# A change to a kernel

A Trainium2 kernel in raw Bass. Each change is traced through the code before it is run; then its result is given, and at the end why.

## The inputs

From the reference program:

~~~python
kernel_name = 'mk_xattn_ffn_d4_seqx_r4_7d67ff'
~~~

The reference program's inputs, by name, type and shape:

~~~text
x: float32 [8, 256, 256]
ctx_1024: float32 [8, 256, 256]
mask_BxS2_bk0: bool [8, 256]
L0_xattn_rms_scale: float32 [256]
L0_xattn_q_w: float32 [4, 256, 64]
L0_xattn_kv_w: float32 [2, 1, 256, 64]
L0_xattn_out_w: float32 [4, 64, 256]
L0_ffn_Wg: float32 [256, 8]
L0_ffn_W1: float32 [8, 256, 512]
L0_ffn_b1: float32 [8, 512]
L0_ffn_W2: float32 [8, 512, 256]
L0_ffn_b2: float32 [8, 256]
L1_xattn_Wq: float32 [256, 256]
L1_xattn_bq: float32 [256]
L1_xattn_Wk: float32 [256, 256]
L1_xattn_bk: float32 [256]
L1_xattn_Wv: float32 [256, 256]
L1_xattn_bv: float32 [256]
L1_xattn_Wo: float32 [256, 256]
L1_xattn_bo: float32 [256]
L1_ffn_gate_W: float32 [256, 8]
L1_ffn_gate_b: float32 [8]
L1_ffn_W1: float32 [8, 256, 512]
L1_ffn_b1: float32 [8, 512]
L1_ffn_W2: float32 [8, 512, 256]
L1_ffn_b2: float32 [8, 256]
L1_ffn_ln_gamma: float32 [256]
L1_ffn_ln_beta: float32 [256]
L2_xattn_ig_kernel: float32 [768, 4]
L2_xattn_ig_bias: float32 [4]
L2_xattn_fg_kernel: float32 [768, 4]
L2_xattn_fg_bias: float32 [4]
L2_xattn_outnorm_weight: float32 [4, 64]
L2_ffn_W_r: float32 [256, 256]
L2_ffn_W_k: float32 [256, 256]
L2_ffn_W_v: float32 [256, 256]
L2_ffn_mu_r: float32 [256]
L2_ffn_mu_k: float32 [256]
L3_xattn_Wq: float32 [256, 256]
L3_xattn_bq: float32 [256]
L3_xattn_Wk: float32 [256, 256]
L3_xattn_bk: float32 [256]
L3_xattn_Wv: float32 [256, 256]
L3_xattn_bv: float32 [256]
L3_xattn_Wo: float32 [256, 256]
L3_xattn_bo: float32 [256]
L3_ffn_router_w: float32 [8, 256]
L3_ffn_router_b: float32 [8]
L3_ffn_W: float32 [8, 256, 512]
L3_ffn_V: float32 [8, 256, 512]
L3_ffn_W_out: float32 [8, 512, 256]
~~~

## The kernel

This version passes the check below. Parts that the changes do not touch are left out, as marked.

~~~python
from contextlib import ExitStack
import numpy as np
import concourse.bass as bass
from concourse import mybir
F32 = mybir.dt.float32
BF16 = mybir.dt.bfloat16
I32 = mybir.dt.int32
U32 = mybir.dt.uint32
U8 = mybir.dt.uint8
ALU = mybir.AluOpType
ACT = mybir.ActivationFunctionType
AX = mybir.AxisListType
P = 128
B, S, D = 8, 256, 256
TPB = S // P
NT = B * TPB
DC = D // P
LN_EPS = 1e-5
E, H = 8, 512
HC = H // P
R = 128
TILES = 2 * B * S // R + E
CAPACITY = 512
# ... lines 24 to 36 left out
def prime(eng, *sems):
    for sem in sems:
        eng.sem_inc(sem, PRIMED)
def semaphores(nc, ctx, name):
    made = []
    def clear():
        nc.clear_and_free_semaphores(made)
        nc.all_engine_barrier(sem_only=True)
    ctx.callback(clear)
    def sem(n):
        made.append(nc.alloc_semaphore(name + n))
        return made[-1]
    return sem
class Programs:
    def __init__(self, sync, gpsimd, scalar, vector, tensor):
        self.sync, self.gpsimd, self.scalar, self.vector, self.tensor = sync, gpsimd, scalar, vector, tensor
def in_one_block(nc, PS, rt, attend, experts):
# ... lines 54 to 57 left out
    with nc.Block() as block:
# ... lines 59 to 67 left out
        def _(act):
            of_attention()
            attend.scalar(act)
            of_experts()
            experts.scalar(act)
        @block.vector
        def _(vector):
            of_attention()
            attend.vector(vector)
            of_experts()
            experts.vector(vector)
        @block.tensor
        def _(pe):
            of_attention()
            attend.tensor(pe)
            of_experts()
            experts.tensor(pe)
class Chain:
    def __init__(self, eng, sem, base=0):
        self.eng, self.sem, self.base, self.n = eng, sem, base, 0
    def __call__(self, ins):
        self.n += 1
        ins.then_inc(self.sem, 1)
        self.eng.wait_ge(self.sem, self.base + self.n)
def bcast(ap, n):
    return ap.unsqueeze(2).to_broadcast([ap.shape[0], ap.shape[1], n])
def layer_norm_stats(vector, X, stats, moments, var_eps, stats_done, ready, eps=LN_EPS):
    for t in range(NT):
        vector.bn_stats(stats[:, t, :], X[:, t, :]).then_inc(stats_done, 1)
    for t in range(NT):
        vector.wait_ge(stats_done, t + 1)
        vector.bn_aggr(moments[:, t, :], stats[:, t, :]).then_inc(stats_done, 1)
    vector.wait_ge(stats_done, 2 * NT)
    vector.tensor_scalar(var_eps[:, :], moments[:, :, 1], eps, None, ALU.add).then_inc(ready, 1)
def layer_norm_root(pool, G, rstd, var_eps, var_ready, rstd_ready):
    pool.wait_ge(var_ready, 1)
    pool.tensor_tensor(rstd[:, :], var_eps[:, :], G.mhalf(NT), ALU.pow).then_inc(rstd_ready, 1)
def over_batches(eng, front, pair, pairs, finish):
    def body(b, q, before, after):
        for g in range(pairs):
            pair(b, q, g, before)
            if before is not None and g in finish:
                finish[g](before, 1 - q)
            if after is not None and g in front:
# ... lines 112 to 115 left out
    with eng.Fori(0, B // 2 - 1) as two:
# ... lines 117 to 119 left out
    body(B - 1, 1, B - 2, None)
    pair(B, 0, 0, B - 1)
    for piece in finish.values():
        piece(B - 1, 1)
# ... lines 124 to 130 stand in the diff
    BEHIND = 3
    LAST = PAIRS * B
    X, PS, name = G.X, G.PS, layer + "_"
    w, vec, w_landed = G.weights["w_" + layer], G.weights["v_" + layer], G.landed[layer]
    sb = lambda n, shape, dt=F32: ctx.enter_context(nc.sbuf_tensor(name + n, shape, dt))
    sem = lambda n: sems(name + n)
# ... lines 137 to 143 stand in the diff
    nmax = sb("nmax", [P, 2, TPB, P])
    vaug = sb("vaug", [P, 2, TPB, HEADS, VW])
    probT = took[:, 0:SLOTS, :, :]
    oT = sb("oT", [P, 4, S])
# ... lines 148 to 154 stand in the diff
    v_done, v_ready = sem("v_done"), sem("v_ready")
    s_done, max_ready = sem("s_done"), sem("max_ready")
    maxT_done, top_ready = sem("maxT_done"), sem("top_ready")
    t_done, prob_ready, pv_done = sem("t_done"), sem("prob_ready"), sem("pv_done")
# ... lines 159 to 161 left out
    bo_added, added = sem("bo_added"), sem("added")
# ... lines 163 to 165 left out
    ps_s, ps_t = [PS[2], PS[3]], [PS[4], PS[5]]
    def place(i):
        return i // 8, i // 4 % 2, 32 * (i % 4)
    def sync_program(sync):
# ... lines 170 to 181 stand in the diff
                    ins = pool.tensor_scalar(xn[:, i, :], X[:, t, :], moments[:, t, 0:1], rstd[:, t:t + 1],
                                             ALU.subtract, ALU.mult)
                ins.then_inc(xn_ready, 1)
                pool.wait_ge(xn_ready, b + 1)
                x = X[:, TPB * b:TPB * (b + 1), :]
                pool.tensor_tensor(x, x, bo.unsqueeze(1).to_broadcast([P, TPB, D]), ALU.add).then_inc(bo_added, 1)
            if b >= 4:
                rt.root(pool, b - 4)
                rt.normalize(pool, b - 4)
            if b >= 5:
                rt.scatter(pool, b - 5)
    def scalar_program(act):
        act.wait_ge(w_landed, 16 * 2)
        act.mul(nbq[:, :], bq, -0.25)
        act.mul(q_scale[:, 0:1], G.const("even16"), -0.25)
        act.mul(q_scale[:, 1:2], G.const("odd16"), -0.25).then_inc(nbq_ready, 1)
        act.wait_ge(nbq_ready, 1)
        def keys(b):
            act.wait_ge(k_done, b + 1)
            after(act, t_done, HEADS * (b - 1))
            for p, rows in enumerate(("even16", "odd16")):
                for c in range(DC):
                    ins = act.activation(k[:, b % 2, p, c, :], ps_q[:, c * S:(c + 1) * S], ACT.Identity,
                                         bias=bk[:, DC * p + c:DC * p + c + 1], scale=G.const(rows))
# ... lines 206 to 235 left out
        for u in range(LAST + PAIRS):
# ... lines 237 to 248 left out
            if s == 4 and b >= 2:
                rt.turned(act, b - 2)
            if s == 6 and b:
                enc_turned(b - 1)
# ... lines 253 to 265 stand in the diff
        def values(b):
            vector.wait_ge(v_done, b + 1)
            after(vector, pv_done, 4 * (b - 1))
# ... lines 269 to 296 left out
        def add(b):
# ... lines 298 to 300 left out
            vector.tensor_tensor(x, ps_q[:, :].rearrange("p (k d) -> p k d", d=D), x, ALU.add).then_inc(added, 1)
        rt.begin(vector)
        values(0)
        for u in range(LAST + PAIRS):
            b, s = divmod(u, PAIRS)
            if s == 0 and b >= 2:
                vector.wait_ge(added, b - 1)
                rt.moments_of(vector, b - 2)
            if u < LAST:
                maximum(2 * u)
            if u % 2 == 0 and 0 <= (u - 2) // 2 < 4 * B:
# ... lines 312 to 317 stand in the diff
                rt.choose(vector, b - 2)
            if s == 5:
                if b + 1 < B:
# ... lines 321 to 326 left out
        vector.wait_ge(added, B)
    def tensor_program(pe):
# ... lines 329 to 342 left out
        def project_k(b):
            pe.wait_ge(ctx_landed[b % 2], 16 * (b // 2 + 1))
            after(pe, q_ready, b + 1 if b else 0)
            project(1, ctxT[:, b % 2, :, :]).then_inc(k_done, 1)
# ... lines 347 to 350 left out
        def project_q(b):
            pe.wait_ge(xnT_ready, b + 1)
            if b:
                after(pe, added, b - 2)
# ... lines 355 to 358 left out
        def project_v(b):
# ... lines 360 to 363 left out
            for i in range(TPB):
                for c in range(DC):
                    ins = pe.matmul(to[:, i * D:(i + 1) * D], ctxT[:, b % 2, c, i * P:(i + 1) * P], w[:, 2, c, :],
# ... lines 367 to 439 left out
        def count_chosen(b):
            pe.wait_ge(k_ready, min(b + 5, B))
            after(pe, added, b + 2)
# ... lines 443 to 447 left out
        def route(b):
            pe.wait_ge(v_ready, min(b + 4, B))
            after(pe, added, b + 1)
# ... lines 451 to 457 left out
        for u in range(LAST + PAIRS):
# ... lines 459 to 480 left out
                if b >= 2:
                    route(b - 2)
                turn_enc(b - 1)
# ... lines 484 to 498 stand in the diff
TOKENS = B * S
ROW = D + 8
TOK, TO, SHARE = D, D + 1, D + 2
LATER = 2 * ROW
class Dispatch:
    def __init__(self, nc, G, ctx, sems, name, layer, joint, capacity=None):
        sb = lambda n, shape, dt=F32: ctx.enter_context(nc.sbuf_tensor(name + n, shape, dt))
        sem = lambda n: sems(name + n)
        self.G, self.joint, self.capacity = G, joint, capacity
        self.W = 1 if joint else 2
        self.w, self.bias = G.weights["w_" + layer], G.weights["b_" + layer]
        self.w_landed = G.landed[layer]
        self.stats, self.moments = sb("stats", [P, NT, 6]), sb("moments", [P, NT, 2])
        self.var_eps, self.rstd = sb("var_eps", [P, NT]), sb("rstd", [P, NT])
        self.xT = sb("xT", [P, 2, DC, S])
        self.logits, self.best = sb("logits", [P, 2, TPB, E]), sb("best", [P, NT, 8])
        self.best_at = sb("best_at", [P, NT, 8], U32)
        self.expert = sb("expert", [P, NT, 2])
        self.chosen = sb("chosen", [P, 2, TPB, 3, E], BF16)
        self.before, self.ones = sb("before", [P, P], BF16), sb("ones", [P, P], BF16)
        self.rank = sb("rank", [P, TPB, self.W, E])
        self.picked = sb("picked", [P, TPB, 2, E])
        self.src = sb("src", [P, NT, ROW])
        self.running = sb("running", [P, self.W, E])
        self.slot = sb("slot", [P, NT, 2])
        self.slots = sb("slots", [P, NT, 2], U32)
        self.tiles, self.tiles_i = sb("tiles", [P, self.W, E]), sb("tiles_i", [P, self.W, E], I32)
        self.first = sb("first", [P, self.W, E])
        self.bounds = sb("bounds", [P, self.W, 3, E], I32)
        self.chain_s, self.ran = sem("chain"), 0
        self.moments_ready, self.rstd_ready, self.xn_ready = sem("moments_ready"), sem("rstd_ready"), sem("xn_ready")
        self.xT_done, self.xT_ready, self.logits_done = sem("xT_done"), sem("xT_ready"), sem("logits_done")
        self.chosen_ready, self.counted, self.placed = sem("chosen_ready"), sem("counted"), sem("placed")
        self.weight, self.total = sb("weight", [P, 2, TPB, E]), sb("total", [P, TPB])
        self.shifted, self.weighed = sem("shifted"), sem("weighed")
        self.logits_read, self.counts_read = sem("logits_read"), sem("counts_read")
        self.scattered, self.ends_ready, self.bounds_ready = sem("scattered"), sem("ends_ready"), sem("bounds_ready")
        self.padded = [[sem(f"padded{n}{e}_") for e in range(E)] for n in range(self.W)]
# ... lines 537 to 545 left out
        vector.tensor_copy(self.before[:, :], self.G.const("before"))
# ... lines 547 to 550 left out
    def moments_of(self, vector, b):
# ... lines 552 to 557 left out
        pair = slice(TPB * b, TPB * (b + 1))
        vector.tensor_scalar(self.var_eps[:, pair], self.moments[:, pair, 1], LN_EPS, None,
                             ALU.add).then_inc(self.moments_ready, 1)
    def root(self, pool, b):
        pair = slice(TPB * b, TPB * (b + 1))
        pool.wait_ge(self.moments_ready, b + 1)
        pool.tensor_tensor(self.rstd[:, pair], self.var_eps[:, pair], self.G.mhalf(TPB), ALU.pow).then_inc(self.rstd_ready, 1)
    def normalize(self, eng, b):
        eng.wait_ge(self.rstd_ready, b + 1)
        for t in (TPB * b, TPB * b + 1):
            ins = eng.tensor_scalar(self.src[:, t, 0:D], self.G.X[:, t, :], self.moments[:, t, 0:1],
                                       self.rstd[:, t:t + 1], ALU.subtract, ALU.mult)
        ins.then_inc(self.xn_ready, 1)
# ... lines 571 to 598 left out
    def choose(self, vector, b):
        pair, q = slice(TPB * b, TPB * (b + 1)), b % 2
# ... lines 601 to 630 left out
        before, ones = self.before[:, :], self.ones[:, :]
# ... lines 632 to 638 left out
    def place(self, vector, b):
        pair, q = slice(TPB * b, TPB * (b + 1)), b % 2
# ... lines 641 to 653 left out
        if self.joint:
            vector.tensor_copy(self.src[:, pair, TO:TO + 1], self.expert[:, pair, 0:1])
        else:
            second = self.slot[:, pair, 1:2]
            vector.tensor_scalar(self.src[:, pair, TO:TO + 1], second, 2.0, 1.0, ALU.mult, ALU.add)
# ... lines 659 to 662 left out
            vector.tensor_tensor(self.src[:, pair, SHARE:SHARE + 2], self.weight[:, q, :, 0:2], bcast(self.total[:, :], 2), ALU.mult)
        vector.tensor_copy(self.slots[:, pair, :], self.slot[:, pair, :]).then_inc(self.placed, 1)
    def scatter(self, pool, b):
        pool.wait_ge(self.placed, b + 1)
        for t in (TPB * b, TPB * b + 1):
            for k in range(2):
                rows = self.G.rows[0 if self.joint or k == 0 else 1]
                pool.indirect_dma_start(rows[:, :], bass.IndirectOffsetOnAxis(self.slots[:, t, k:k + 1], 0),
# ... lines 671 to 674 left out
    def rows(self, n):
        rows = self.G.rows[n]
        return rows.rearrange("(n k) d -> n (k d)", k=2) if n else rows
    def bound(self, vector):
        chain = lambda ins: self.chain(vector, ins)
        region = self.G.const("region").unsqueeze(1).to_broadcast([P, self.W, E])
        tiles, first = self.tiles[:, :, :], self.first[:, :, :]
        vector.wait_ge(self.counts_read, B)
        vector.tensor_copy(self.bounds[:, :, 2, :], self.running[:, :, :]).then_inc(self.ends_ready, 1)
        chain(vector.tensor_tensor(tiles, self.running[:, :, :], region, ALU.subtract))
        if self.capacity:
            chain(vector.tensor_scalar(tiles, tiles, float(self.capacity), None, ALU.min))
        chain(vector.tensor_scalar(tiles, tiles, float(R - 1), 1.0 / R, ALU.add, ALU.mult))
        chain(vector.tensor_scalar(self.tiles_i[:, :, :], tiles, -0.498, None, ALU.add))
        chain(vector.tensor_scalar(tiles, self.tiles_i[:, :, :], 1.0, None, ALU.max))
        for k in range(self.W):
            ins = vector.tensor_tensor_scan(self.first[:, k, :], self.G.const("ones")[:, 0:E], self.tiles[:, k, :], 0.0,
# ... lines 692 to 694 left out
        chain(vector.tensor_tensor(first, first, tiles, ALU.subtract))
        chain(vector.scalar_tensor_tensor(out=tiles, in0=region, scalar=1.0 / R, in1=first, op0=ALU.mult, op1=ALU.subtract))
        vector.tensor_copy(self.bounds[:, :, 1, :], tiles).then_inc(self.bounds_ready, 1)
    def pad(self, eng, n, pads, experts):
        for e in experts:
            at = eng.value_load(self.bounds[0:1, n, 2, e:e + 1], min_val=0, max_val=SPARE - R)
            eng.dma_start(self.rows(n)[bass.ds(at, R), :], pads[e % 2][:, :]).then_inc(self.padded[n][e], 16)
class Pass:
    def __init__(self, sem, p):
        s = lambda n: sem(f"{n}{p}_")
        self.x_landed, self.xT_done, self.xT_ready = s("x_landed"), s("xT_done"), s("xT_ready")
        self.h_done, self.hT_ready = s("h_done"), [s("hT0_ready"), s("hT1_ready")]
        self.gate_ready, self.gated = s("gate_ready"), s("gated")
# ... lines 708 to 714 stand in the diff
    HALVES = ((0, 1), (2, 3))
    X, PS = G.X, G.PS
    sb = lambda m, shape, dt=F32: ctx.enter_context(nc.sbuf_tensor(name + m, shape, dt))
    sem = lambda n: sems(name + n)
    up = [[sb(f"up{q}{i}", [P, DC, H]) for i in range(UP)] for q in range(WB)]
# ... lines 720 to 731 stand in the diff
    biases_landed, affine_landed = sem("biases_landed"), sem("affine_landed")
    weights_landed = [sem(f"weights{q}_landed") for q in range(WB)]
    shifted, weight_ready, share_s = sem("shifted"), sem("weight_ready"), sem("shares")
    took_landed = [sem(f"took{t}_landed") for t in range(NT)]
    added, stats_done = [sem("first_added"), sem("both_added")], sem("stats_done")
# ... lines 737 to 744 left out
    def ends_of(eng, p):
        return [eng.value_load(rt.bounds[0:1, p, 0, e:e + 1], min_val=0, max_val=TILES) for e in range(E)]
# ... lines 747 to 750 left out
    def rows_of(eng, p, e):
        start = eng.value_load(rt.bounds[0:1, p, 1, e:e + 1], min_val=0, max_val=E * CAP_TILES)
        return lambda j: rt.rows(p)[bass.ds(((j + start).with_bounds(min_val=0, max_val=E * CAP_TILES - 1)) * R, R), :]
    def all_stored(eng, at, count):
        pairs = (count + 1) >> 1
        for k in range(2):
            eng.wait_ge(at.stored[k], 16 * (k + 1) + 16 * pairs)
            eng.sem_inc(went_on, 1)
    def gain(pool, b):
        pair = slice(TPB * b, TPB * (b + 1))
        pool.wait_ge(scaled, b + 1)
# ... lines 762 to 768 stand in the diff
                    continue
                if k == 0:
                    vector.wait_ge(took_landed[t], 16)
                else:
# ... lines 773 to 784 stand in the diff
            vector.wait_ge(z_root, b + 1)
            for t in (TPB * b, TPB * b + 1):
                ins = vector.tensor_scalar(took[:, t, 1, :], took[:, t, 0, :], z_moments[:, t, 0:1], z_rstd[:, t:t + 1],
                                           ALU.subtract, ALU.mult)
            ins.then_inc(scaled, 1)
        def add(b):
# ... lines 791 to 793 left out
            vector.tensor_tensor(x, x, took[:, TPB * b:TPB * (b + 1), 1, :], ALU.add)
        for b in range(B):
            pair = slice(TPB * b, TPB * (b + 1))
            for t in (TPB * b, TPB * b + 1):
                vector.wait_ge(took_landed[t], 16)
                ins = vector.bn_stats(z_stats[:, t, :], took[:, t, 0, :])
            ins.then_inc(stats_done, 1)
            if b >= 2:
                add(b - 2)
            vector.wait_ge(stats_done, 2 * b + 1)
            for t in (TPB * b, TPB * b + 1):
                ins = vector.bn_aggr(z_moments[:, t, :], z_stats[:, t, :])
            ins.then_inc(stats_done, 1)
            vector.wait_ge(stats_done, 2 * b + 2)
            vector.tensor_scalar(z_var[:, pair], z_moments[:, pair, 1], LN_EPS, None, ALU.add).then_inc(z_ready, 1)
# ... lines 809 to 813 left out
    def sync_program(sync):
        for n in range(WB - 1):
            load(sync, n)
        if biases is not None:
            sync.dma_start(b1[:, :, :].rearrange("p e c -> p (e c)"), biases[0]).then_inc(biases_landed, 16)
            sync.dma_start(b2[:, :, :].rearrange("p e d -> p (e d)"), biases[1]).then_inc(biases_landed, 16)
        if BOOST:
            sync.dma_start(gamma_beta[:, :, :].rearrange("p i d -> p (i d)"), affine).then_inc(affine_landed, 16)
# ... lines 822 to 824 left out
        for p, at in enumerate(passes):
# ... lines 826 to 832 left out
            def tiles(e, lo, hi):
                sync.wait_ge(rt.padded[p][e], 16)
                rows = rows_of(sync, p, e) if e else first
                with sync.Fori(lo, hi) as j:
                    sync.wait_ge(at.xT_ready, PRIMED + j)
                    sync.dma_start(xt[:, 0:width[p]], rows(j)).then_inc(at.x_landed, 16)
            count = each_expert(ends, tiles)
# ... lines 840 to 846 stand in the diff
            sync.dma_start(took[:, t, :, :].rearrange("p k d -> p (k d)"),
                           G.yout[2 * P * t:2 * P * (t + 1), :].rearrange("(p k) d -> p (k d)", k=2)).then_inc(took_landed[t], 16)
        if out_rows is not None:
            for b in range(B):
                pair = slice(TPB * b, TPB * (b + 1))
                sync.wait_ge(added[1], TPB * (b + 1))
                sync.dma_start(out_rows[:, pair, :], X[:, pair, :]).then_inc(out_stored, 16)
            sync.wait_ge(out_stored, 16 * B)
        sync.wait_ge(passes[-1].x_landed, PRIMED + 16 * count + 16)
        sync.sem_inc(went_on, 1)
    def gpsimd_program(pool):
        for p, at in enumerate(passes):
            for i, k in enumerate((0, 1, 1)):
                at_row = 2 * TOKENS + (3 + 3 * p + i) * R
                pool.dma_start(G.yout[at_row:at_row + R, :], X[:, 0, :]).then_inc(at.stored[k], 16)
        rt.root(pool, B - 1)
# ... lines 863 to 869 left out
        for p, at in enumerate(passes):
            away, width = (G.rows[1], ROW) if BOOST and p == 0 else (G.yout, D)
# ... lines 872 to 878 left out
            with pool.Fori(0, (count + 1) >> 1) as j:
                for k in range(2):
                    pool.wait_ge(at.y_ready, PRIMED + 2 * j + k + 1)
                    pool.sem_inc(went_on, 1)
                    if k:
                        pool.wait_ge(at.stored[1], 32 + 16 * j)
                        pool.sem_inc(went_on, 1)
                    pool.indirect_dma_start(away[:, :], bass.IndirectOffsetOnAxis(to[:, k:k + 1], 0),
                                            (z if p else y)[:, k, 0:width], None).then_inc(at.stored[k], 16)
        if BOOST:
            for b in range(B):
                pair = slice(TPB * b, TPB * (b + 1))
                pool.wait_ge(z_ready, b + 1)
                pool.tensor_tensor(z_rstd[:, pair], z_var[:, pair], G.mhalf(TPB), ALU.pow).then_inc(z_root, 1)
# ... lines 893 to 895 left out
    def load(eng, n):
        q, e = n % WB, n % E
        for i in reversed(range(UP)):
            eng.dma_start(up[q][i][:, :, :], weights[i][e].rearrange("(c p) n -> p c n", p=P)).then_inc(weights_landed[q], 16)
        eng.dma_start(down[q][:, :, :], weights[UP][e].rearrange("(c p) n -> p c n", p=P)).then_inc(weights_landed[q], 16)
# ... lines 901 to 937 left out
    def vector_program(vector):
        def lay_pads():
            lo, _ = CONST["pads"]
            trash, none, beside = (G.consts[:, lo + k:lo + k + 1] for k in range(3))
            tiles = [pad for of in pads for pad in of]
# ... lines 943 to 984 left out
        for p, at in enumerate(passes):
# ... lines 986 to 1008 left out
            def expert(e, lo, hi):
                with vector.Fori(lo, hi) as j:
                    if GLU:
# ... lines 1012 to 1014 left out
                        vector.tensor_tensor(flat(hT), ps_h[1][:, :], flat(gate), ALU.mult).then_inc(at.gated, 1)
                        vector.wait_ge(at.gated, PRIMED + j + 1)
                        vector.wait_ge(at.h_done, PRIMED + 2 * j + 2)
                        for i, (m, _) in enumerate(HALVES):
                            part = flat(hT)[:, m * R:(m + 2) * R]
                            vector.tensor_tensor(part, ps_h[0][:, m * R:(m + 2) * R], part, ALU.mult).then_inc(at.hT_ready[i], 1)
                    else:
# ... lines 1022 to 1024 left out
                        for m in HALVES[1]:
                            ins = vector.tensor_scalar(hT[:, m, :], ps_h[1][:, (m - 2) * R:(m - 1) * R],
# ... lines 1027 to 1042 left out
                    if GLU:
                        vector.tensor_copy(out_to(y), ps_y[:, 0:D]).then_inc(at.y_ready, 1)
                    elif p:
                        vector.tensor_tensor(y2[:, :], ps_y[:, 0:D], b2[:, e, :], ALU.add).then_inc(at.summed, 1)
                        vector.wait_ge(at.summed, PRIMED + j + 1)
# ... lines 1048 to 1051 left out
                    else:
                        vector.tensor_tensor(out_to(y), ps_y[:, 0:D], b2[:, e, :], ALU.add).then_inc(at.y_ready, 1)
            count = each_expert(ends, expert)
            vector.wait_ge(at.y_ready, PRIMED + count)
# ... lines 1056 to 1062 stand in the diff
        rt.count(pe, B - 2)
        rt.turn(pe, B - 1)
        rt.route(pe, B - 1)
        rt.count(pe, B - 1)
        pe.wait_ge(rt.bounds_ready, 1)
        for p, at in enumerate(passes):
            prime(pe, at.xT_done, at.h_done, at.y_done)
            ends = ends_of(pe, p)
            def transposes(j):
                pe.wait_ge(at.x_landed, PRIMED + 16 * j + 16)
                pe.wait_ge(at.xT_ready, PRIMED + j)
                for c in range(DC):
                    to = ps_t[:, c * R:(c + 1) * R]
# ... lines 1076 to 1082 left out
            def expert(e, lo, hi):
# ... lines 1084 to 1086 left out
                with pe.Fori(lo, hi) as j:
                    pe.wait_ge(at.xT_ready, PRIMED + j + 1)
                    for i in reversed(range(UP)):
                        for m in range(HC):
                            into = ps_h[i][:, m * R:(m + 1) * R] if GLU else ps_h[m // 2][:, m % 2 * R:(m % 2 + 1) * R]
# ... lines 1092 to 1094 left out
                            if GLU and m == HC - 1 or not GLU and m % 2:
# ... lines 1096 to 1098 left out
                    for i, half in enumerate(HALVES):
                        pe.wait_ge(at.hT_ready[i], PRIMED + j + 1)
                        for m in half:
                            ins = pe.matmul(ps_y[:, 0:D], hT[:, m, :], down[q][:, m, :], start=m == 0, stop=m == HC - 1)
                    ins.then_inc(at.y_done, 1)
            each_expert(ends, expert)
    return Programs(sync_program, gpsimd_program, scalar_program, vector_program, tensor_program)
# ... lines 1106 to 1123 stand in the diff
    with ExitStack() as ctx:
        sems, took = shared(nc, ctx, "l3_")
        rt = Dispatch(nc, G, ctx, sems, "r3_", "route3", True, CAPACITY)
        attend = mha_block(nc, G, ctx, sems, took, "mha3", a["ctxT"], rt)
        experts = moe_block(nc, G, ctx, sems, took, "f3_", rt, (a["W_3"], a["V_3"], a["Wout_3"]), None, capacity=CAPACITY,
                            over_all=False, out_rows=G.out_rows)
        in_one_block(nc, G.PS, rt, attend, experts)
MASK_FILL = 1e30
def l0_attention(nc, G, ctx, sems, took, a, rt):
    HEADS, DH, HALF = 4, 64, 32
    RMS_EPS = 1e-6
    X, PS, name = G.X, G.PS, "a0_"
    sb = lambda n, shape, dt=F32: ctx.enter_context(nc.sbuf_tensor(name + n, shape, dt))
    sem = lambda n: sems(name + n)
    w, wk, wv, gain = (G.weights[n] for n in ("w_att0", "wk_att0", "wv_att0", "gain_att0"))
    context = sb("context", [P, NT, D])
    mask, fill = sb("mask", [P, B, S], U8), sb("fill", [P, B, S], BF16)
    kept = took[:, 8:12, :, :].rearrange("p a i s -> p (a i) s")
    share = sb("share", [P, P], BF16)
    stats, moments = sb("stats", [P, NT, 6]), sb("moments", [P, NT, 2])
# ... lines 1144 to 1146 left out
    xn, cn, xnT, cnT = (took[:, at, :, :] for at in range(12, 16))
# ... lines 1148 to 1151 left out
    prob, probT = took[:, 0:HEADS, :, :], took[:, HEADS:2 * HEADS, :, :]
# ... lines 1153 to 1163 left out
    encT_ready, out_done, added = sem("encT_ready"), sem("out_done"), sem("added")
    ps_x, ps_k, ps_o, ps_p, ps_s = PS[0], PS[1], PS[2], PS[3], PS[4:8]
    def sync_program(sync):
        def load(b, c):
            pair = slice(TPB * b, TPB * (b + 1))
            sync.dma_start(X[:, pair, :], G.x_rows[:, pair, :]).then_inc(x_in[b], 16)
            if c:
                sync.dma_start(context[:, pair, :], G.ctx_rows[:, pair, :]).then_inc(c_in[b], 16)
        load(0, False)
        G.keep(sync, "att0")
        for b in range(1, B):
            load(b, True)
# ... lines 1176 to 1178 left out
        for layer in KEPT:
# ... lines 1180 to 1182 left out
    def gpsimd_program(pool):
        def roots(b):
            pool.wait_ge(squares_ready, b + 1)
            pool.tensor_tensor(factors[:, b, :], squares[:, b, :], G.mhalf(2 * TPB), ALU.pow).then_inc(factors_ready, 1)
# ... lines 1187 to 1197 left out
    def scalar_program(act):
# ... lines 1199 to 1201 left out
        act.dma_start(mask[:, :, :].rearrange("p b s -> p (b s)"), a["kept"].to_broadcast([P, B * S])).then_inc(mask_in, 16)
        def normalize(b):
            act.wait_ge(c_in[b], 16)
            act.wait_ge(factors_ready, b + 1)
            after(act, xT_done, b)
            for i in range(TPB):
                ins = act.activation(cn[:, i, :], context[:, TPB * b + i, :], ACT.Copy,
                                     scale=factors[:, b, TPB + i:TPB + i + 1])
            ins.then_inc(cn_ready, 1)
# ... lines 1211 to 1243 left out
        act.copy(kept[:, :, :], mask[:, :, :]).then_inc(kept_ready, 1)
# ... lines 1245 to 1275 left out
    def vector_program(vector):
        step = Chain(vector, chain_s)
        vector.memset(share[:, :], 1.0 / HALF).then_inc(share_ready, 1)
        def moments_in(b):
            pair = slice(TPB * b, TPB * (b + 1))
# ... lines 1281 to 1294 left out
            vector.scalar_tensor_tensor(out=squares[:, b, TPB:2 * TPB], in0=square[:, :], scalar=RMS_EPS,
                                        in1=c_moments[:, pair, 1], op0=ALU.add, op1=ALU.add).then_inc(squares_ready, 1)
        def normalize(b):
            vector.wait_ge(factors_ready, b + 1)
            after(vector, xT_done, b)
            for i in range(TPB):
                t = TPB * b + i
                ins = vector.tensor_scalar(xn[:, i, :], X[:, t, :], moments[:, t, 0:1], factors[:, b, i:i + 1],
                                           ALU.subtract, ALU.mult)
            ins.then_inc(xn_ready, 1)
# ... lines 1305 to 1328 left out
        def add(b):
            vector.wait_ge(out_done, b + 1)
            x = X[:, TPB * b:TPB * (b + 1), :]
            vector.tensor_tensor(x, ps_o[:, :].rearrange("p (i d) -> p i d", d=D), x, ALU.add).then_inc(added, 1)
        moments_in(0)
        vector.wait_ge(G.landed["att0"], 16 * 4)
# ... lines 1335 to 1342 left out
        vector.tensor_scalar(fill[:, :, :], kept[:, :, :], -MASK_FILL, MASK_FILL, ALU.mult, ALU.add).then_inc(fill_ready, 1)
# ... lines 1344 to 1348 left out
        for w_ in range(B + 1):
# ... lines 1350 to 1369 left out
            if 0 < w_ < B:
                vector.wait_ge(added, w_)
# ... lines 1372 to 1378 left out
        vector.wait_ge(added, B)
    def tensor_program(pe):
# ... lines 1381 to 1418 left out
        def scores(b):
# ... lines 1420 to 1422 left out
            for i in range(TPB):
                for part in (None, 0, 1):
                    for h in range(HEADS):
                        rows, to = slice(HALF * h, HALF * (h + 1)), ps_s[h][:, i * S:(i + 1) * S]
# ... lines 1427 to 1509 left out
def l2_attention(nc, G, a):
# ... lines 1511 to 1515 left out
    X, PS, name = G.X, G.PS, "a2_"
    BIG = 3.0e38
    with ExitStack() as ctx:
        sb = lambda n, shape, dt=F32: ctx.enter_context(nc.sbuf_tensor(name + n, shape, dt))
        sem = semaphores(nc, ctx, name)
        gates_w, gate_bias, out_gain = (G.weights[n] for n in ("gates_2", "gate_bias_2", "out_gain_2"))
        ctxT = sb("ctxT", [P, B, DC, S])
        stats, moments = sb("stats", [P, NT, 6]), sb("moments", [P, NT, 2])
        var_eps, rstd = sb("var_eps", [P, NT]), sb("rstd", [P, NT])
# ... lines 1525 to 1536 left out
        mean, root = sb("mean", [P, TPB * HEADS]), sb("root", [P, TPB * HEADS])
        context, context_landed = sb("context", [P, NT, D]), sem("context_landed")
        ctx_landed, zeros_ready, vaug_s = sem("ctx_landed"), sem("zeros_ready"), sem("vaug_ready")
        stats_done, var_ready, rstd_ready = sem("stats_done"), sem("var_ready"), sem("rstd_ready")
# ... lines 1541 to 1547 left out
        scaled_ready, gained, added = sem("scaled_ready"), sem("gained"), sem("added")
# ... lines 1549 to 1554 left out
        def _(sync):
            sync.dma_start(ctxT[:, :, :, :].rearrange("p b c s -> p (b c) s"),
                           a["ctxT"].rearrange("b (c p) s -> p (b c) s", p=P)).then_inc(ctx_landed, 16)
            sync.dma_start(context[:, :, :], G.ctx_rows).then_inc(context_landed, 16)
        @block.gpsimd
        def _(pool):
# ... lines 1561 to 1579 left out
            def mask(b, n):
                pool.wait_ge(cT_ready, PRIMED + HEADS * b + n + 1)
                for at in (0, S):
                    part = cT[:, n % 2, at:at + P]
                    ins = pool.tensor_tensor(part, part, G.const("upto"), ALU.mult)
                ins.then_inc(masked_ready, 1)
            def pair(b, q, n, before):
# ... lines 1587 to 1590 left out
            def root_of(b, q):
                pool.wait_ge(var2_ready, PRIMED + b + 1)
                pool.tensor_tensor(root[:, :], root[:, :], G.const("half")[:, 0:TPB * HEADS], ALU.pow).then_inc(root_ready, 1)
            def add(b, q):
# ... lines 1595 to 1599 left out
                pool.tensor_tensor(x, x, h[:, :, :], ALU.add).then_inc(added, 1)
# ... lines 1601 to 1624 left out
        def _(vector):
            prime(vector, xn_ready, xnT_ready, gates_ready, chain_s, expo_ready, cT_ready, h_ready, var2_ready, scaled_ready)
            layer_norm_stats(vector, X, stats, moments, var_eps, stats_done, var_ready)
            vector.wait_ge(G.landed["mlstm"], 16 * 3)
            vector.tensor_tensor(gates_w[:, 1, :, :], gates_w[:, 1, :, :], gates_w[:, 2, :, :], ALU.add).then_inc(gates_summed, 1)
            vector.wait_ge(rstd_ready, 1)
            def normalize(b):
                vector.wait_ge(xT_done, PRIMED + b)
                for k in range(TPB):
                    ins = vector.tensor_scalar(xn[:, k, :], X[:, TPB * b + k, :], moments[:, TPB * b + k, 0:1],
                                               rstd[:, bass.ds(TPB * b + k, 1)], ALU.subtract, ALU.mult)
                ins.then_inc(xn_ready, 1)
# ... lines 1637 to 1688 left out
            def pair(b, q, n, before):
# ... lines 1690 to 1696 left out
            def outputs(b, q):
# ... lines 1698 to 1707 left out
                vector.wait_ge(added, PRIMED + b)
# ... lines 1709 to 1715 left out
            def variance(b, q):
# ... lines 1717 to 1719 left out
                vector.tensor_scalar(root[:, :], root[:, :], 1.0 / DH, 1e-6, ALU.mult, ALU.add).then_inc(var2_ready, 1)
                vector.sem_inc(chain_s, 1)
            def scale(b, q):
                vector.wait_ge(root_ready, PRIMED + b + 1)
                vector.tensor_tensor(by_head(h), by_head(h), bcast(root[:, :], DH), ALU.mult).then_inc(scaled_ready, 1)
            over_batches(vector, {}, pair, HEADS, {1: outputs, 2: variance, 3: scale})
        @block.tensor
        def _(pe):
# ... lines 1728 to 1787 left out
            def pair(b, q, n, before):
# ... lines 1789 to 1809 left out
def l2_ffn(nc, G, a):
    X, PS, name = G.X, G.PS, "f2_"
    with ExitStack() as ctx:
        sb = lambda n, shape, dt=F32: ctx.enter_context(nc.sbuf_tensor(name + n, shape, dt))
        sem = semaphores(nc, ctx, name)
        w, mu = sb("w", [P, 3, DC, D]), sb("mu", [P, 2, DC])
        stats, moments = sb("stats", [P, NT, 6]), sb("moments", [P, NT, 2])
        var_eps, rstd = sb("var_eps", [P, NT]), sb("rstd", [P, NT])
# ... lines 1818 to 1824 left out
        landed, zero_ready = sem("landed"), sem("zero_ready")
        stats_done, var_ready, rstd_ready = sem("stats_done"), sem("var_ready"), sem("rstd_ready")
        step_s, out_s, added = sem("steps"), sem("out"), sem("added")
# ... lines 1828 to 1832 left out
        def _(sync):
            for i in range(3):
                sync.dma_start(w[:, i, :, :], a["w_mix"][i].rearrange("(c p) n -> p c n", p=P)).then_inc(landed, 16)
            sync.dma_start(mu[:, :, :].rearrange("p i c -> p (i c)"), a["mu_mix"]).then_inc(landed, 16)
# ... lines 1837 to 1862 left out
        def _(vector):
# ... lines 1864 to 1866 left out
            vector.wait_ge(landed, 16 * 4)
            vector.wait_ge(rstd_ready, 1)
# ... lines 1869 to 1886 left out
            def body(b, q, more):
# ... lines 1888 to 1891 left out
                vector.wait_ge(added, PRIMED + b)
# ... lines 1893 to 1896 left out
                vector.tensor_tensor(x, x, out[:, :, :], ALU.add).then_inc(added, 1)
# ... lines 1898 to 1900 left out
        def _(pe):
            prime(pe, xT_done, k_done, r_done, v_done)
            ident = G.const("ident")
            pe.wait_ge(landed, 16 * 4)
# ... lines 1905 to 1939 left out
class Shared:
    def __init__(self, X, consts, PS):
        self.X, self.consts, self.PS = X, consts, PS
# ... lines 1943 to 1945 left out
    def mhalf(self, n):
        return self.const("half")[:, 0:n]
KEPT = {"att0": (("gain_att0", [DC]), ("wk_att0", [DC, P]), ("wv_att0", [DC, 64]), ("w_att0", [2, DC, D])),
        "route0": (("w_route0", [DC, E]), ("b_route0", [E])),
        "mha1": (("w_mha1", [4, DC, D]), ("v_mha1", [4 * DC + 2 * D])),
# ... lines 1951 to 1954 left out
def build(nc, a, out):
    x_rows = a["x"].rearrange("b (k p) d -> p (b k) d", p=P)
    out_rows = out.rearrange("b (k p) d -> p (b k) d", p=P)
    with ExitStack() as ctx:
        X = ctx.enter_context(nc.sbuf_tensor("X", [P, NT, D], F32))
        consts = ctx.enter_context(nc.sbuf_tensor("consts", [P, CONSTS], F32))
# ... lines 1961 to 1970 stand in the diff
            for n, shape in parts:
                G.weights[n] = ctx.enter_context(nc.sbuf_tensor("kept_" + n, [P] + shape, F32))
        G.out_rows, G.out_written = out_rows, False
        G.rows = [nc.dram_tensor(f"rows{i}", ((i + 1) * (SPARE + 2 * R), ROW), F32, kind="Internal").ap() for i in range(2)]
        G.yout = nc.dram_tensor("yout", (2 * TOKENS + 9 * R, D), F32, kind="Internal").ap()
        G.x_rows, G.ctx_rows = x_rows, a["ctx"].rearrange("b (k p) d -> p (b k) d", p=P)
        def keep(eng, layer):
            for n, shape in KEPT[layer]:
                to, source = G.weights[n], a[n]
                if len(shape) == 3:
                    to, source = to[:, :, :, :].rearrange("p i c n -> p (i c) n"), source.rearrange("i (c p) n -> p (i c) n", p=P)
                elif len(shape) == 2:
# ... lines 1983 to 1985 left out
                eng.dma_start(to, source).then_inc(G.landed[layer], 16)
        G.keep = keep
        for layer in LAYERS:
            layer(nc, G, a)
        with nc.Block() as block:
            @block.sync
            def _(sync):
                if not G.out_written:
                    sync.dma_start(out_rows, X[:, :, :]).then_inc(stored, 16)
                    sync.wait_ge(stored, 16)
# ... lines 1996 to 2003 stand in the diff
)
def constants():
    c = np.zeros((P, CONSTS), np.float32)
# ... lines 2007 to 2043 left out
def kernel(**inputs):
# ... lines 2045 to 2048 left out
    rows = lambda a: np.broadcast_to(a.reshape(1, -1), (P, a.size))
    chunks = lambda a: T(a.reshape(-1, P))
    cat = lambda *a: np.ascontiguousarray(np.concatenate(a, axis=1))
    laid = {"x": i["x"], "consts": constants(), "ctx": i["ctx_1024"],
            "ctxT": np.ascontiguousarray(i["ctx_1024"].transpose(0, 2, 1))}
# ... lines 2054 to 2059 left out
    for n in "13":
        part = lambda m: by_feature(i[f"L{n}_xattn_{m}"]) if m[1] in "qk" else i[f"L{n}_xattn_{m}"]
# ... lines 2062 to 2096 left out
~~~

## The check

Each version is built for the chip and then run in the instruction-level simulator with its race detector on. The run must end, and the outputs must be finite and agree with the reference within bounds. A version can fail by a data race, a semaphore race, a deadlock, NaN or inf, wrong values, a read of memory that it has not written, or a refusal by the build. The simulator fills memory that was never written with NaN and refuses most reads of bytes that still belong to an earlier tile. The race detector takes semaphore waits and drains, with what follows from them, as order. Queue order serves between TensorE's matmuls and transposes, except in the row-tile case below; on another engine it does not order a compute instruction's write after an earlier compute instruction's read, whatever the distance. It also counts as data races, when nothing orders them, two engines on one PSUM bank and 32-partition quadrant, reads included; two matmuls from different row tiles of one tiling mode into one bank and quadrant; and two Pool instructions in which different Q7 cores both read or both write the same 16 partitions, the cores being counted from each operand's start partition. A wait on an engine's compute instruction covers its earlier compute instructions. Most reads of SBUF or PSUM bytes last written under another tensor's name are refused, padding included.

## Change 1, to the kernel above

~~~diff
--- before.py
+++ after.py
@@ -124,7 +124,7 @@
 def after(eng, sem, count):
     if count > 0:
         eng.wait_ge(sem, count)
-def mha_block(nc, G, ctx, sems, took, layer, ctx_t, rt):
+def mha_block(nc, G, ctx, sems, took, layer, ctx_t, rt, incoming=None):
     HEADS, DH = 16, D // 16
     VW, SLOTS = 32, 8
     PAIRS = HEADS // 2
@@ -137,7 +137,8 @@
     nbq = sb("nbq", [P, 2 * DC])
     q_scale = sb("q_scale", [P, 2])
     ctxT = sb("ctxT", [P, 2, DC, S])
-    stats, moments, var_eps, rstd = G.stats, G.moments, G.var_eps, sb("rstd", [P, NT])
+    stats, moments = sb("stats", [P, NT, 6]), sb("moments", [P, NT, 2])
+    var_eps, rstd = sb("var_eps", [P, NT]), sb("rstd", [P, NT])
     xn, xnT = sb("xn", [P, TPB, D]), sb("xnT", [P, DC, S])
     q = sb("q", [P, 2, 2, DC, S])
     q_top, k = (took[:, at:at + 4, :, :].rearrange("p (r i) c s -> p r i c s", i=2) for at in (8, 12))
@@ -148,7 +149,8 @@
     rsum = sb("rsum", [P, TPB, HEADS])
     enc, encT = sb("enc", [P, TPB, D]), sb("encT", [P, DC, S])
     ctx_landed = [sem("ctx0_landed"), sem("ctx1_landed")]
-    stats_done, var_ready, rstd_ready = sem("stats_done"), sem("var_ready"), sem("rstd_ready")
+    arrived_s, summed = sem("arrived"), sem("summed")
+    var_ready, rstd_ready = sem("var_ready"), sem("rstd_ready")
     nbq_ready, ones_ready, zeros_ready = sem("nbq_ready"), sem("ones_ready"), sem("zeros_ready")
     xn_ready, xT_done, xnT_ready = sem("xn_ready"), sem("xT_done"), sem("xnT_ready")
     k_done, k_ready, q_done, q_ready = sem("k_done"), sem("k_ready"), sem("q_done"), sem("q_ready")
@@ -170,12 +172,17 @@
         for b in range(B):
             after(sync, v_done, b - 1)
             sync.dma_start(ctxT[:, b % 2, :, :], ctx_t[b].rearrange("(c p) n -> p c n", p=P)).then_inc(ctx_landed[b % 2], 16)
+            if incoming and b >= 2:
+                sync.wait_ge(summed, b - 1)
+                incoming.load(sync, b)
     def gpsimd_program(pool):
-        layer_norm_root(pool, G, rstd, var_eps, var_ready, rstd_ready)
-        pool.wait_ge(rstd_ready, 1)
         pool.wait_ge(w_landed, 16 * 2)
         for b in range(B + 3):
             if b < B:
+                pair = slice(TPB * b, TPB * (b + 1))
+                pool.wait_ge(var_ready, b + 1)
+                pool.tensor_tensor(rstd[:, pair], var_eps[:, pair], G.mhalf(TPB), ALU.pow).then_inc(rstd_ready, 1)
+                pool.wait_ge(rstd_ready, b + 1)
                 after(pool, xT_done, b)
                 for i in range(TPB):
                     t = TPB * b + i
@@ -253,13 +260,40 @@
             if s == 7 and b >= 2 and not rt.joint:
                 rt.weigh(act, b - 2)
     def vector_program(vector):
-        if G.moments_made:
-            vector.sem_inc(var_ready, 1)
-        else:
-            layer_norm_stats(vector, X, stats, moments, var_eps, stats_done, var_ready)
-        G.moments_made = False
+        arrived = [0]
+        def arrive(b, part):
+            tiles, pair = (TPB * b, TPB * b + 1), slice(TPB * b, TPB * (b + 1))
+            after(vector, arrived_s, arrived[0])
+            if part < 2:
+                if not incoming:
+                    return
+                if part == 0:
+                    vector.wait_ge(incoming.landed[b % 2], 16 * (b // 2 + 1))
+                for i, t in enumerate(tiles):
+                    ins = vector.scalar_tensor_tensor(out=X[:, t, :], in0=incoming.ring[:, b % 2, i, part, :],
+                                                      scalar=incoming.share[:, part, t:t + 1], in1=X[:, t, :],
+                                                      op0=ALU.mult, op1=ALU.add)
+                if part:
+                    ins.then_inc(summed, 1)
+                    vector.wait_ge(summed, b + 1)
+                    return
+            elif part == 2:
+                for t in tiles:
+                    ins = vector.bn_stats(stats[:, t, :], X[:, t, :])
+            elif part == 3:
+                for t in tiles:
+                    ins = vector.bn_aggr(moments[:, t, :], stats[:, t, :])
+            else:
+                vector.tensor_scalar(var_eps[:, pair], moments[:, pair, 1], LN_EPS, None, ALU.add).then_inc(var_ready, 1)
+                return
+            ins.then_inc(arrived_s, 1)
+            arrived[0] += 1
+        for part in range(5):
+            arrive(0, part)
         vector.memset(nmax[:, :, :, :], 0.0).then_inc(zeros_ready, 1)
         vector.memset(vaug[:, :, :, :, :], 1.0).then_inc(ones_ready, 1)
+        for part in range(5):
+            arrive(1, part)
         vector.wait_ge(w_landed, 16 * 2)
         vector.wait_ge(zeros_ready, 1)
         vector.wait_ge(ones_ready, 1)
@@ -312,6 +346,8 @@
                 top((u - 2) // 2)
             if u < LAST:
                 maximum(2 * u + 1)
+            if b + 2 < B and 1 <= s <= 5:
+                arrive(b + 2, s - 1)
             if s == 3 and b >= 3:
                 rt.place(vector, b - 3)
             if s == 6 and b >= 2:
@@ -484,15 +520,6 @@
             if s == 7 and b:
                 project_out(b - 1)
     return Programs(sync_program, gpsimd_program, scalar_program, vector_program, tensor_program)
-def moments_step(vector, X, stats, moments, step, made, stats_done):
-    if 0 <= step - 2 < NT:
-        t = step - 2
-        vector.wait_ge(made, t + 1)
-        vector.bn_stats(stats[:, t, :], X[:, t, :]).then_inc(stats_done, 1)
-    if 0 <= step - 3 < NT:
-        t = step - 3
-        vector.wait_ge(stats_done, max(2 * t, 1))
-        vector.bn_aggr(moments[:, t, :], stats[:, t, :]).then_inc(stats_done, 1)
 CAP_TILES = B * S // R + 1
 REGION = CAP_TILES * R
 SPARE = E * REGION
@@ -708,7 +735,7 @@
         self.y_done, self.y_ready, self.stored = s("y_done"), s("y_ready"), [s("stored0"), s("stored1")]
         self.based, self.summed = s("based"), s("summed")
         self.marked = s("marked")
-def moe_block(nc, G, ctx, sems, took, name, rt, weights, biases, capacity=None, over_all=True, affine=None, out_rows=None):
+def moe_block(nc, G, ctx, sems, took, name, rt, weights, biases, capacity=None, over_all=True, affine=None, out_rows=None, leaving=None):
     GLU, BOOST = biases is None, affine is not None
     UP = len(weights) - 1
     WB = 3
@@ -720,12 +747,12 @@
     down = [sb(f"down{q}", [P, HC, D]) for q in range(WB)]
     b1, b2 = sb("b1", [P, E, HC]), sb("b2", [P, E, D])
     xt, xT = sb("xt", [P, LATER if BOOST else ROW]), sb("xT", [P, DC, R])
-    hT, gate = sb("hT", [P, HC, R]), sb("gate", [P, HC, R])
+    hT, gate = sb("hT", [P, HC, R]), sb("gate", [P, HC, R]) if GLU else None
     y, z, y2 = sb("y", [P, 2, ROW]), sb("z", [P, 2, D]), sb("y2", [P, D])
     half, base = sb("half", [P, P]), sb("base", [P, 2, D])
     marks, to = sb("marks", [P, TILES + 1, 4]), sb("to", [P, 2], U32)
     weight, total = sb("weight", [P, NT, 8]), sb("total", [P, NT])
-    share, kept = sb("share", [P, 2, NT]), sb("kept", [P, NT, 2])
+    share, kept = leaving.share if leaving else sb("share", [P, 2, NT]), sb("kept", [P, NT, 2])
     gamma_beta = sb("gamma_beta", [P, 2, D])
     z_stats, z_moments = sb("z_stats", [P, NT, 6]), sb("z_moments", [P, NT, 2])
     z_var, z_rstd = sb("z_var", [P, NT]), sb("z_rstd", [P, NT])
@@ -762,7 +789,7 @@
         pool.tensor_tensor(took[:, pair, 1, :], took[:, pair, 1, :],
                            gamma_beta[:, 0, :].unsqueeze(1).to_broadcast([P, TPB, D]), ALU.mult).then_inc(gained, 1)
     def combine(vector):
-        for step in range(NT + 3):
+        for step in range(NT + 1):
             for behind, k in ((0, 0), (1, 1)):
                 t = step - behind
                 if not 0 <= t < NT:
@@ -773,12 +800,6 @@
                     vector.wait_ge(added[0], t + 1)
                 vector.scalar_tensor_tensor(out=X[:, t, :], in0=took[:, t, k, :], scalar=share[:, k, t:t + 1],
                                             in1=X[:, t, :], op0=ALU.mult, op1=ALU.add).then_inc(added[k], 1)
-            if out_rows is None:
-                moments_step(vector, X, G.stats, G.moments, step, added[1], stats_done)
-        if out_rows is None:
-            vector.wait_ge(stats_done, 2 * NT)
-            vector.tensor_scalar(G.var_eps[:, :], G.moments[:, :, 1], LN_EPS, None, ALU.add)
-            G.moments_made = True
     def fuse(vector):
         def finish(b):
             pair = slice(TPB * b, TPB * (b + 1))
@@ -840,7 +861,10 @@
             sync.wait_ge(at.xT_ready, PRIMED + count)
             sync.dma_start(xt[:, 0:width[p]], rt.rows(p)[0:R, :]).then_inc(at.x_landed, 16)
             all_stored(sync, at, count)
-        for t in range(NT):
+        if leaving:
+            for b in range(2):
+                leaving.load(sync, b)
+        for t in () if leaving else range(NT):
             if BOOST:
                 sync.dma_start(took[:, t, 0, :], G.yout[P * t:P * (t + 1), :]).then_inc(took_landed[t], 16)
                 continue
@@ -1056,7 +1080,7 @@
             vector.sem_inc(at.y_ready, 1)
         if BOOST:
             fuse(vector)
-        else:
+        elif not leaving:
             combine(vector)
     def tensor_program(pe):
         pe.wait_ge(rt.w_landed, 32)
@@ -1106,18 +1130,32 @@
 def shared(nc, ctx, name):
     sems = semaphores(nc, ctx, name)
     return sems, ctx.enter_context(nc.sbuf_tensor(name + "took", [P, NT, 2, D], F32))
-def l0(nc, G, a):
+class Handed:
+    def __init__(self, nc, G, ctx, sems):
+        self.yout = G.yout
+        self.ring = ctx.enter_context(nc.sbuf_tensor("ring", [P, 2, TPB, 2, D], F32))
+        self.share = ctx.enter_context(nc.sbuf_tensor("ring_share", [P, 2, NT], F32))
+        self.landed = [sems(f"ring{r}_landed") for r in range(2)]
+    def load(self, eng, b):
+        rows = self.yout[2 * S * b:2 * S * (b + 1), :].rearrange("(i p k) d -> p i (k d)", i=TPB, k=2)
+        eng.dma_start(self.ring[:, b % 2, :, :, :].rearrange("p i k d -> p i (k d)"), rows).then_inc(self.landed[b % 2], 16)
+def l0_and_l1(nc, G, a):
+    with ExitStack() as ctx:
+        handed = Handed(nc, G, ctx, semaphores(nc, ctx, "l01_"))
+        l0(nc, G, a, handed)
+        l1(nc, G, a, handed)
+def l0(nc, G, a, handed):
     with ExitStack() as ctx:
         sems, took = shared(nc, ctx, "l0_")
         rt = Dispatch(nc, G, ctx, sems, "r0_", "route0", True)
         attend = l0_attention(nc, G, ctx, sems, took, a, rt)
-        experts = moe_block(nc, G, ctx, sems, took, "f0_", rt, (a["W1_0"], a["W2_0"]), (a["b1_0"], a["b2_0"]))
+        experts = moe_block(nc, G, ctx, sems, took, "f0_", rt, (a["W1_0"], a["W2_0"]), (a["b1_0"], a["b2_0"]), leaving=handed)
         in_one_block(nc, G.PS, rt, attend, experts)
-def l1(nc, G, a):
+def l1(nc, G, a, handed):
     with ExitStack() as ctx:
         sems, took = shared(nc, ctx, "l1_")
         rt = Dispatch(nc, G, ctx, sems, "r1_", "route1", False)
-        attend = mha_block(nc, G, ctx, sems, took, "mha1", a["ctxT"], rt)
+        attend = mha_block(nc, G, ctx, sems, took, "mha1", a["ctxT"], rt, handed)
         experts = moe_block(nc, G, ctx, sems, took, "f1_", rt, (a["W1_1"], a["W2_1"]), (a["b1_1"], a["b2_1"]), affine=a["affine1"])
         in_one_block(nc, G.PS, rt, attend, experts)
 def l3(nc, G, a):
@@ -1961,10 +1999,6 @@
         PS = [ctx.enter_context(nc.psum_tensor(f"bank{i}", [P, 512], F32)) for i in range(8)]
         stored = ctx.enter_context(nc.semaphore("stored"))
         G = Shared(X, consts, PS)
-        G.moments_made = False
-        G.stats = ctx.enter_context(nc.sbuf_tensor("x_stats", [P, NT, 6], F32))
-        G.moments = ctx.enter_context(nc.sbuf_tensor("x_moments", [P, NT, 2], F32))
-        G.var_eps = ctx.enter_context(nc.sbuf_tensor("x_var_eps", [P, NT], F32))
         G.weights, G.landed = {}, {}
         for layer, parts in KEPT.items():
             G.landed[layer] = ctx.enter_context(nc.semaphore(f"weights_{layer}_landed"))
@@ -1996,8 +2030,7 @@
                 for layer, parts in KEPT.items():
                     sync.wait_ge(G.landed[layer], 16 * len(parts))
 LAYERS = (
-    l0,
-    l1,
+    l0_and_l1,
     l2_attention,
     l2_ffn,
     l3,
~~~

### Trace

1. Inventory, in the diff's order.
 - `mha_block` gains `incoming`. `stats`, `moments` and `var_eps` become its own tensors, and semaphores `arrived_s` and `summed` replace `stats_done`.
 - Sync loads the ring for b>=2 behind `summed`.
 - Pool takes the root per batch behind `var_ready >= b+1`.
 - Vector gets `arrive(b, part)`: batches 0 and 1 before the loop, then batch b+2 at s=1..5.
 - `moments_step` is removed.
 - `moe_block` gains `leaving`: `gate` only if GLU, `share` from the handed object, two ring loads in place of the `took` loads, and no `combine`.
 - `Handed` holds `ring [P,2,TPB,2,D]`, `ring_share` and two landed semaphores around l0 and l1. The G.stats family goes.

2. Does the ring carry the rows that `took` carried? Old: tile t reads `yout[2P*t : 2P*(t+1)]` as `(p k)`, so row 256t+2p+k. New: batch b starts at 512b, and `(i p k)` gives 512b+256i+2p+k. With t=2b+i the rows are equal. Both sides of the DMA have 128 partitions first, then i, then 512 contiguous floats. The layout holds.

3. Are the yout writes finished before the first loads? `all_stored(sync, at, count)` waits for both `stored` semaphores, then `leaving.load(sync, b)` runs for 0 and 1. l1's later writes to rows below 2*TOKENS come from its expert pass, which follows routing, which follows all arrivals. The pool's early writes go to rows from 2*TOKENS+3R up. Closed.

4. Ring reuse. `load(2)` waits `summed >= 1`, which `arrive(0,1)` raises on its second tile. Part 0 was already waited for through `after(vector, arrived_s, arrived[0])`, and a wait on a compute instruction covers the engine's earlier compute instructions. Load 7 waits `summed >= 6`, the sum of batch 5, in the same slot 1. The vector waits landed 16*(b//2+1): 16 for batches 0 and 1, 32 for 2 and 3, 64 for 7. Only one load per slot is in flight, as the Trainium skill asks for DMA semaphores. No mixing of increments.

5. Vector read-after-write inside `arrive`. The skill says queue order does not make a same-engine read safe. Part 1 waits for part 0, then `vector.wait_ge(summed, b + 1)` before `bn_stats`. Parts 3 and 4 wait on `arrived_s`. Without `incoming` (l3) parts 0 and 1 return and the count stays consistent. The pool's read of X, moments and var_eps follows `var_ready`, which covers them. Operands are SBUF, with a [P,1] scalar: legal.

6. Names and lifetimes. `leaving.share if leaving else sb(...), sb("kept"...)` parses as a pair; so does the `gate` line. The printed uses of `gate` stand under GLU. The writer of `share` is left out; l0's final vector wait on `y_ready` covers earlier vector work. `ring` is made outside l0, keeps one name, and its semaphores are cleared only after l1. Space: 8192+128 bytes are added, while 2048 for `gate`, 128 for the old `share` and the 576 of G.stats go in l0. That is about +5.5 KiB; the total cannot be formed.

7. Does sync hang? Load(b+2) needs `v_done >= b+1` and `summed >= b+1`. `values(b)` already waited v_done b+1 on the vector before batch b, and `arrive(b)` ended in batch b-2. So part 0 at (b, s=1) can be met. ctxT of b is issued ahead of the wait on `summed`. Closed.

8. Does the pool's new wait fit the rest of its loop? Pool iteration n first waits `var_ready >= n+1`, and only after that runs `rt.root(pool, n-4)` and `rt.normalize(pool, n-4)`. So routing's normalize of batch b-2 sits in iteration b+2 and now needs `var_ready >= b+3`. That is part 4 of `arrive(b+2)`, issued by the vector at (b, s=5), for b+2<8. Before the change `var_ready` was a single early increment, so the pool was not tied to the vector's step.

9. Who consumes that normalize? Scalar calls `rt.turned(act, b - 2)` at `s == 4` of the same b. It takes the transposes that tensor makes from the normalized rows (`rt.turn`). With b=2: turned(0) at (2,4) needs normalize(0), in pool iteration 4, needing `var_ready >= 5`, which comes from `arrive(4, 4)` at vector (2,5).

10. Can the vector reach (2,5) while scalar and tensor stand there? At u=21 the vector first runs `maximum(42)` and `maximum(43)`, which read scores that tensor makes; only then comes `arrive`. If tensor stands in `rt.turn(0)` at step s<=4, it has not issued the scores of step 5, and the scores go to only two banks, `ps_s`. The circle is: tensor waits for pool, pool for vector part 4, vector for scores, scores for tensor. The queues are in order, so nothing passes the blocked wait.

11. The step of `rt.turn` in the tensor loop is in lines left out. If it came at s>=5 after the step's scores, the vector would finish part 4 and the circle would open. Scalar's `s == 4` for `turned` and `s == 6` for `enc_turned` point to matching tensor steps, so a turn at s=3 or 4 is likelier. The printed `route` waits `v_ready >= min(b+4, B)`, for b-2 the values of b+1 at vector (b,5). It can stand no earlier than step 5, again consistent with a turn just before it.

12. Remaining places. Pool `scatter(b-5)` and `root(b-4)` wait on vector work at (b-2, 3) and (b-2, 0), both earlier than part 4, so they add nothing. For b=6 and b=7 no arrivals remain and the wait falls away. The first trips, iterations 0 and 1, are fed before the loop.

13. Weighing. Data order, addresses and semaphore counts all close. The riskiest point is pool's `pool.wait_ge(var_ready, b + 1)` standing before routing's normalize, with its increment one step after scalar's `turned`. On the likely placement of the turn it is a certain cycle, first met in batch 2. Lesser doubts are SBUF space and the unseen tensor lines. The forecast is a deadlock, with moderate confidence.

Verdict before the run: it deadlocks (chance of passing: 42 in 100).

### Result

The version deadlocked.

~~~text
DeadlockException: Deadlock detected!
simulate(): machine quiescent with 14 timeline(s) still parked — deadlock:
  Core 0: PE waits for PL, PL waits for DVE, DVE waits for PE.
  The program has branches, so an instruction said to be still to come may never run.
  Core 0: PE is stuck at I-9851 (Matmult, kernel.py:604): l1_r1_xn_ready (Sem113) is 0 and must be >= 1. PL I-4988 (TensorScalarPtr, kernel.py:595) would add 1, but comes 7 instructions after I-4977, where PL is stuck; 7 more instructions would add to it.
  Core 0: PL is stuck at I-4977 (TensorTensor, kernel.py:184): l1_mha1_var_ready (Sem147) is 4 and must be >= 5. DVE I-6869 (TensorScalarPtr, kernel.py:287) would add 1, but comes 12 instructions after I-6850, where DVE is stuck; 3 more instructions would add to it.
  Core 0: DVE is stuck at I-6850 (EventSemaphore, just before kernel.py:314): l1_mha1_s_done (Sem161) is 40 and must be >= 41. PE I-9862 (Matmult, kernel.py:422) would add 1, but comes 9 instructions after I-9851, where PE is stuck; 87 mor
~~~

## Trying a fix

Steps 8 to 10 found this circle: pool iteration 4 lacks `var_ready` 5, vector lacks `s_done` 41 at `maximum(40)`, tensor lacks `l1_r1_xn_ready` 1. `rt.root` and `rt.normalize` need only the vector's step (b-2, 0), so they belong ahead of the new wait in each pool iteration.

~~~diff
--- before.py
+++ after.py
@@ -179,4 +179,7 @@
         pool.wait_ge(w_landed, 16 * 2)
         for b in range(B + 3):
+            if b >= 4:
+                rt.root(pool, b - 4)
+                rt.normalize(pool, b - 4)
             if b < B:
                 pair = slice(TPB * b, TPB * (b + 1))
@@ -193,7 +196,4 @@
                 x = X[:, TPB * b:TPB * (b + 1), :]
                 pool.tensor_tensor(x, x, bo.unsqueeze(1).to_broadcast([P, TPB, D]), ALU.add).then_inc(bo_added, 1)
-            if b >= 4:
-                rt.root(pool, b - 4)
-                rt.normalize(pool, b - 4)
             if b >= 5:
                 rt.scatter(pool, b - 5)
~~~

Pool's `normalize(0)` now needs `moments_ready` 1, made at vector step (2, 0), so tensor can go on to the scores that vector needs before `arrive(4, 4)`. No count or space changes, and both layers using `mha_block` are mended. The left-out tensor step that transposes attention's `xn` likely falls in the next batch; a race hidden by the deadlock remains possible. Passing is likely. Chance of passing: 84 in 100.

The patched version passed the check.

The run confirms that with `root` and `normalize` ahead of the wait the circle is gone, in both layers that use `mha_block`; the patched version was not run on a chip. The patch cures the fault and keeps the whole change. Attention's normalize now also stands behind `moments_ready`, raised at (b-2, 0), before the (b-2, 5) it needs anyway. `maximum(40)` and the place of the `xn` transposes rested on left-out lines. The printed code shows no other place that needs mending.

## Why change 1 failed

A queue does not pass a blocked wait, so a new wait also delays everything behind it. The rule comes from the code and the message. The Trainium skill's PSUM page calls the Pool, Vector and Scalar queues strict FIFO and keeps matmuls in program order, so a chip would hang too (not run). Before the change `var_ready` was raised once, early, for all tiles, and the same order was harmless.

The trace in hindsight. The forecast was right, and by the real cause. Steps 8 to 10 decided it, and they hold.

Step 10 places the Vector's obstacle at u=21; by the semaphore count it likely stops already at u=20, which the step's reasoning allows.

Step 11 rested on left-out lines: the place of the turn in the tensor loop was inferred from the scalar side. The message confirms that the turn precedes the needed scores. Step 6 also leaned on omitted text, for the writer of `share` and the space total. The patched version keeps the ring and passes, which settles the doubts about space and addresses for this check.

To carry over. When one early semaphore increment is split into per-batch increments, check what else stands behind the new wait on the same in-order queue, and whether the late increment itself depends on that work through other engines.
